# A change to a kernel

A Trainium2 kernel in raw Bass. Each change is traced through the code before it is run; then its result is given, and at the end why.

## The inputs

From the reference program:

~~~python
kernel_name = 'mk_xattn_ffn_d1_seqx_r4_6feb5a'
~~~

The reference program's inputs, by name, type and shape:

~~~text
x: float32 [4, 1024, 256]
ctx_1024: float32 [4, 154, 256]
mask_SxS2_bk0: bool [1024, 154]
L0_xattn_Wq: float32 [256, 256]
L0_xattn_bq: float32 [256]
L0_xattn_Wk: float32 [256, 256]
L0_xattn_bk: float32 [256]
L0_xattn_Wv: float32 [256, 256]
L0_xattn_bv: float32 [256]
L0_ffn_gate_w: float32 [16, 256]
L0_ffn_w_gate: float32 [16, 256, 128]
L0_ffn_w_up: float32 [16, 256, 128]
L0_ffn_w_down: float32 [16, 128, 256]
L0_ffn_sw_gate: float32 [256, 128]
L0_ffn_sw_up: float32 [256, 128]
L0_ffn_sw_down: float32 [128, 256]
~~~

## The kernel

This version passes the check below. Parts that the changes do not touch are left out, as marked.

~~~python
from contextlib import ExitStack
import concourse.bass as bass
from concourse import mybir
ALU = mybir.AluOpType
ACT = mybir.ActivationFunctionType
AX_X = mybir.AxisListType.X
F32 = mybir.dt.float32
F32R = mybir.dt.float32r
U32 = mybir.dt.uint32
U8 = mybir.dt.uint8
P = 128
LN_EPS = 1e-5
NORM_EPS = 1e-12
MASKED = -3e38
HI, LO = 0, 1
SPLIT_ACT = {'A0': 3, 'A1': 4, 'exps': 4, 'probs': 6, 'V3': 9, 't2_hi': 10, 'tanh_scores': 13, 'tanh1': 14, 'hidden': 16, 'end': 17}
SPLIT_DVE = {'A0': 3, 'A1': 4, 'exps': 4, 'probs': 4, 'V3': 4, 't2_hi': 4, 'tanh_scores': 12, 'tanh1': 14, 'hidden': 16, 'end': 17}
POOL_SPLIT = [4, 10]
TURN_C0 = 0
WARM = {'start': 16, 'attend': 14, 'turn_ln2': 24, 'logits': 16, 'turn_z': 6}
PE_AT = {'turn_x': (1.5, 1.5), 'scores': (3.5, 3.5), 'turn_p': (6.5, 6.5), 'attend': (8.5, 8.5), 'turn_ln2': (11.5, 11.5), 'logits': (13.5,), 'turn_z': (14.0,), 'turn_c': (15.5,)}
ACT_AT = {'t1_hi': (2.5, 2.5), 'exps': (4.5, 4.5), 'probs_hi': (7.5, 7.5), 't2_hi': (12.5, 12.5), 'read_z': (14.0,), 'tanh_scores': (14.5,), 'combine_rows': (16.5,)}
DVE_AT = {'ln1_stats': (0.5,), 'ln1_aggr': (0.5,), 'ln1_scale': (1.5, 1.5), 't1_lo': (2.5, 2.5), 'maxes': (4.5, 4.5), 'sum_reciprocal': (5.5,), 'probs_lo': (7.5, 7.5), 'residual': (9.5, 9.5), 'ln2_stats': (9.5,), 'ln2_aggr': (9.5,), 'ln2_scale': (10.5, 10.5), 't2_lo': (12.5, 12.5), 'sum_logits': (14.5,), 'top_eight': (15.5,), 'weights': (15.5,)}
POOL_AT = {'add_bias': (1.5,), 'ln1_std': (0.5,), 'ln2_std': (9.5,), 'inverse_norm': (10.5,)}
def xattn_moe_kernel(nc, x, ctx, mask, Wq, bq, Wk, bk, Wv, bv, gate_w, w_gate, w_up, w_down,
                     sw_gate, sw_up, sw_down, out):
    B, S, D = x.shape
    KEYS = ctx.shape[1]
    E, _, H = w_gate.shape
    TOK = 512
    TILES = TOK // P
    CHUNKS = B * S // TOK
    KD = D // P
    NE = E + 1
    TAIL = KEYS - P
    STACK = 96
    CKEYS = B * KEYS
    CT = -(-CKEYS // P)
    HALF = CKEYS // 2
    PAIRS = E // 2
    PLACES = 4
    WCOLS = 2 * KD * H + D
    UP0, DN0 = KD * H, 2 * KD * H
    SCALE = float(D) ** -0.5
    assert S == 2 * TOK and KD == 2 and H == P and 0 < TAIL <= 32 and E % 4 == 0 and NE % 2 == 1
    assert HALF <= 512 and CT * D + 2 * KD * CKEYS + D <= PLACES * 2 * TOK
    x_rows = x.rearrange("b s d -> (b s) d").rearrange("(c j p) d -> c p j d", p=P, j=TILES)
    c_rows = nc.dram_tensor("c_rows", [E, TOK], F32, kind="Internal").ap()
    out_rows = out.rearrange("b s d -> (b s) d").rearrange("(c j p) d -> c p j d", p=P, j=TILES)
    ctx_rows = ctx.rearrange("b s d -> (b s) d")
    with ExitStack() as stack:
        def sb(name, shape, dt=F32):
            return stack.enter_context(nc.sbuf_tensor(name, shape, dt))
        def sem(name):
            return stack.enter_context(nc.semaphore(name))
        W = sb("W", [P, NE, 2, WCOLS], F32R)
        A = sb("A", [P, B, KD, 2, KEYS], F32R)
        brow = sb("brow", [P, CKEYS])
        V = sb("V", [P, B, 2, D], F32R)
        Vtail = sb("Vtail", [STACK, B, D], F32R)
        G = sb("G", [P, KD, 2 * E], F32R)
# ... lines 62 to 66 left out
        xn = sb("xn", [P, TILES, D])
        xT = sb("xT", [P, 2, 2, KD, TOK], F32R)
        keepb = sb("keepb", [P, TILES, KEYS])
        att = sb("att", [P, TILES, KEYS])
        ptail = sb("ptail", [STACK, TOK], F32R)
        stats = sb("stats", [P, TILES, 6])
        meanvar = sb("meanvar", [P, TILES, 2])
        small = sb("small", [P, 12, TILES])
        var_eps, rstd, nmax, esum, rsum, rsq, nsq, inorm, ssum, srec = (small[:, i, :] for i in range(10))
        route = sb("route", [P, 4, TILES, E])
        z, score, rest, cw = (route[:, i] for i in range(4))
        top8 = sb("top8", [P, TILES, 8])
        cT = sb("cT", [P, TOK])
        cb = sb("cb", [P, PLACES, 2, TOK])
        hidden = sb("hidden", [P, 2, 2, TOK])
        ew = hidden[:, 0]
        h = hidden[:, 1]
        hs = sb("hs", [P, 2, 2, TOK], F32R)
        zT = sb("zT", [2 * E, TOK])
        STAGES = 3
        stage = sb("stage", [P, STAGES, WCOLS])
        cb_flat = cb[:].rearrange("p a b t -> p (a b t)")
        KD_KEYS = KD * CKEYS
        ctx_in = cb_flat[:, 0:CT * D].rearrange("p (t d) -> p t d", t=CT)
        wk_in = x2[:, 1, 0:KD, :]
        wq_in = x2[:, 0, 0:KD, :]
        wv_in = x2[:, 1, KD:2 * KD, :]
        ctxT = cb_flat[:, CT * D:CT * D + KD_KEYS].rearrange("p (k c) -> p k c", k=KD)
        wqT = hidden[:, 0, 0:KD, 0:D]
        KT = cb_flat[:, CT * D + KD_KEYS:CT * D + 2 * KD_KEYS].rearrange("p (k c) -> p k c", k=KD)
        bk_col = sb("bk_col", [P, KD])
        bq_col = sb("bq_col", [P, KD])
        bq_rep = hidden[:, 1, 0, 0:KD * P].rearrange("p (k m) -> p k m", k=KD)
        bv_row = hidden[0:1, 1, 1, 0:D]
        ones1 = sb("ones1", [1, P])
        gw_in = cb_flat[0:E, CT * D + 2 * KD_KEYS:CT * D + 2 * KD_KEYS + D]
        gw_n = zT[0:E, 0:D]
        gsq = sb("gsq", [E, 4])
        mask_in = cT[:].bitcast(U8)[:, 0:S // P * KEYS].rearrange("p (t k) -> p t k", k=KEYS)
        zero_keys = att[:, 0, :]
        def bank(name):
            return stack.enter_context(nc.psum_tensor(name, [P, 512], F32))
        gate_ps = [bank(f"gate_ps{i}") for i in range(2)]
        up_ps = [bank(f"up_ps{i}") for i in range(2)]
        y_ps = [bank(f"y_ps{i}") for i in range(2)]
        f_ps = [bank(f"f_ps{i}") for i in range(2)]
        v_ps = [up_ps, up_ps, gate_ps, gate_ps]
        (ctx_loaded, wk_loaded, wq_loaded, wv_loaded, bk_loaded, bq_loaded, gw_loaded, mask_loaded, x_loaded,
         stored, c_stored) = (
            sem(n) for n in ("ctx_loaded", "wk_loaded", "wq_loaded", "wv_loaded", "bk_loaded", "bq_loaded",
                             "gw_loaded", "mask_loaded", "x_loaded", "stored", "c_stored"))
        cb_loaded = [sem(f"cb_loaded{i}") for i in range(PLACES)]
        staged = [sem(f"staged{i}") for i in range(STAGES)]
        (consts_set, ctx_turned, ctxT_read, wq_turned, wqT_read, kt_made, kt_read, a_made, a_hi, a_lo, brow_made,
         brow_scaled, v_made, v_hi, v_lo, gate_summed, gate_inv, gate_scaled, gate_turned, gate_split,
         keep_set, pads_set, w_hi, w_lo, w_lo_pool) = (
            sem(n) for n in ("consts_set", "ctx_turned", "ctxT_read", "wq_turned", "wqT_read", "kt_made", "kt_read",
                             "a_made", "a_hi", "a_lo", "brow_made", "brow_scaled", "v_made", "v_hi", "v_lo",
                             "gate_summed", "gate_inv", "gate_scaled", "gate_turned", "gate_split", "keep_set",
                             "pads_set", "w_hi", "w_lo", "w_lo_pool"))
        (ln1_stats, ln1_rstd, ln1_done, t1_turned, t1_hi, t1_lo, bias_added, scored, lo_added, maxes, maxed, exped, rsummed, p_turned, p_hi, p_lo,
         attended, x2_made, ln2_stats, ln2_rstd, inv_norms, ln2_done, t2_turned, t2_hi, t2_lo, routed_z, z_read, z_turned, z_summed,
         tanh_z, scores_set, topped, rest_set, picked, combined, c_turned, c_read, bn_step, pool_step) = (
            sem(n) for n in ("ln1_stats", "ln1_rstd", "ln1_done", "t1_turned", "t1_hi", "t1_lo", "bias_added", "scored", "lo_added", "maxes", "maxed",
                             "exped", "rsummed", "p_turned", "p_hi", "p_lo", "attended", "x2_made", "ln2_stats",
                             "ln2_rstd", "inv_norms", "ln2_done", "t2_turned", "t2_hi", "t2_lo", "routed_z", "z_read", "z_turned",
                             "z_summed", "tanh_z", "scores_set", "topped", "rest_set", "picked", "combined",
                             "c_turned", "c_read", "bn_step", "pool_step"))
        (gate_done, up_done, tanh_done, silu_done, prod_done, h_done, h_hi, h_lo, down_done, y_half, y_added) = (
            sem(n) for n in ("gate_done", "up_done", "tanh_done", "silu_done", "prod_done", "h_done",
                             "h_hi", "h_lo", "down_done", "y_half", "y_added"))
        FREE = 2
        def upto(b, hf, per, k):
            return b * (2 * per) + (per * hf + k)
        def first_chunk(b, hf):
            return isinstance(b, int) and b == 0 and hf == 0
        def wait_apart(eng, *waits):
            counts = [n if isinstance(n, int) else eng.to_reg(n) for _, n in waits]
            eng.wait_ge(consts_set, 1)
            for (what, _), n in zip(waits, counts):
                eng.wait_ge(what, n)
        def take(steps, table, at, b, hf):
            for name, step in steps.items():
                for part, place in enumerate(table[name]):
                    if place == at:
                        step(b, hf, part)
        def pair_rows(pair):
            return c_rows[2 * pair:2 * pair + 2, :].rearrange("a t -> (a t)").partition_broadcast(P)
        def lo_split(e):
            if e in by_pool:
                return w_lo_pool, e - by_pool[0] + 1
            return w_lo, e + 1 - len([i for i in by_pool if i < e])
        def slot(hf, e):
            return (NE * hf + e) % 2
        def nxt(hf, e):
            return (hf, e) if e < NE else (hf + 1, e - NE)
        by_pool = range(*POOL_SPLIT)
        block = stack.enter_context(nc.Block())
        @block.sync
        def _(sp):
            sp.sem_inc(stored, 16 * FREE)
            sp.dma_start(ctx_in[:, 0:CT - 1, :], ctx_rows[0:(CT - 1) * P, :].rearrange("(t p) d -> p t d", p=P)) \
                .then_inc(ctx_loaded, 16)
            sp.dma_start(ctx_in[0:CKEYS - (CT - 1) * P, CT - 1, :], ctx_rows[(CT - 1) * P:CKEYS, :]) \
                .then_inc(ctx_loaded, 16)
            sp.dma_start(wk_in[:], Wk.rearrange("(k p) e -> p k e", p=P)).then_inc(wk_loaded, 16)
            sp.dma_start(wq_in, Wq.rearrange("(k p) e -> p k e", p=P)).then_inc(wq_loaded, 16)
            sp.dma_start(bk_col[:], bk.rearrange("(k p) -> p k", p=P), allow_slow_non_contiguous=True) \
                .then_inc(bk_loaded, 16)
            sp.dma_start(xin[:], x_rows[0]).then_inc(x_loaded, 16)
            sp.dma_start(wv_in, Wv.rearrange("(k p) e -> p k e", p=P)).then_inc(wv_loaded, 16)
            sp.dma_start(bv_row, bv.rearrange("(a d) -> a d", a=1)).then_inc(wv_loaded, 16)
            sp.dma_start(bq_col[:], bq.rearrange("(k p) -> p k", p=P), allow_slow_non_contiguous=True) \
                .then_inc(bq_loaded, 16)
            sp.dma_start(mask_in[:], mask.rearrange("(t p) k -> p t k", p=P)).then_inc(mask_loaded, 16)
            sp.dma_start(gw_in, gate_w).then_inc(gw_loaded, 16)
            for e in range(NE):
                if e >= STAGES:
                    sp.wait_ge(w_hi, e - STAGES + 1)
                    sp.wait_ge(*lo_split(e - STAGES))
                g, u, d = (sw_gate, sw_up, sw_down) if e == 0 else (w_gate[e - 1], w_up[e - 1], w_down[e - 1])
                s = stage[:, e % STAGES, :]
                sp.dma_start(s[:, 0:UP0].rearrange("p (k h) -> p k h", k=KD), g.rearrange("(k p) h -> p k h", p=P)) \
                    .then_inc(staged[e % STAGES], 16)
                sp.dma_start(s[:, UP0:DN0].rearrange("p (k h) -> p k h", k=KD), u.rearrange("(k p) h -> p k h", p=P)) \
                    .then_inc(staged[e % STAGES], 16)
                sp.dma_start(s[:, DN0:WCOLS], d).then_inc(staged[e % STAGES], 16)
            sp.wait_ge(x2_made, 2)
            sp.dma_start(xin[:], x_rows[1]).then_inc(x_loaded, 16)
            def spread(b, hf, pair):
                stored_c = (c_stored, upto(b, hf, 16, 16))
                if pair >= PLACES:
                    wait_apart(sp, (h_done, upto(b, hf, NE, 2 * (pair - PLACES) + 3 + FREE)))
                else:
                    wait_apart(sp, (h_done, upto(b, hf - 1, NE, 2 * (pair + PLACES) + 3 + FREE)), stored_c)
                sp.dma_start(cb[:, pair % PLACES].rearrange("p a t -> p (a t)"), pair_rows(pair)) \
                    .then_inc(cb_loaded[pair % PLACES], 16)
            def chunk(b, hf, load):
                for pair in range(PLACES, PAIRS):
                    spread(b, hf, pair)
                if load:
                    sp.wait_ge(x2_made, upto(b, hf, 2, 4))
                    sp.dma_start(xin[:], x_rows[b * 2 + (hf + 2)]).then_inc(x_loaded, 16)
                for pair in range(PLACES):
                    spread(b, hf + 1, pair)
                sp.wait_ge(y_added, upto(b, hf, 2, 2 + FREE))
                sp.dma_start(out_rows[b * 2 + hf], x2[:, hf]).then_inc(stored, 16)
            def last_stores():
                for q in range(2):
                    sp.wait_ge(y_added, 2 * CHUNKS + FREE - 1 + q)
                    sp.dma_start(out_rows[CHUNKS - 1, :, 2 * q:2 * q + 2, :], x2[:, 1, 2 * q:2 * q + 2, :]) \
                        .then_inc(stored, 16)
# ... lines 219 to 227 left out
        def _(pe):
            mm = nc.tensor.matmul
            def three_pass(ps, pairs, first, last):
                for i, ((lh, ll), (rh, rl)) in enumerate(pairs):
                    mm(ps, lh, rh, start=first and i == 0, stop=False)
                    mm(ps, lh, rl, start=False, stop=False)
                    ins = mm(ps, ll, rh, start=False, stop=last and i == len(pairs) - 1)
                return ins
            def keep_warm(step):
                for _ in range(WARM[step]):
                    nc.tensor.transpose(up_ps[0][:, 0:P], ident[:], ident[:])
# ... lines 239 to 254 left out
            def project():
# ... lines 256 to 268 left out
                for k in range(KD):
                    for n in range(2):
                        to = (y_ps if k == 0 else gate_ps)[n][:, 0:HALF]
                        for m in range(KD):
                            ins = mm(to, wqT[:, m, k * P:(k + 1) * P], KT[:, m, n * HALF:(n + 1) * HALF],
                                     start=m == 0, stop=m == KD - 1)
                        ins.then_inc(a_made, 1)
                    if k == 0:
                        pe.wait_ge(consts_set, 2)
# ... lines 278 to 283 left out
            def values(bb):
# ... lines 285 to 289 left out
                for t, (r0, n) in enumerate(((0, P), (P, TAIL))):
                    to = v_ps[bb][t][0:n, 0:D]
                    for k in range(KD):
                        mm(to, ctxT[:, k, bb * KEYS + r0:bb * KEYS + r0 + n], wv_in[:, k, :], start=k == 0,
                           stop=False)
                    ins = mm(to, ones1[0:1, 0:n], bv_row[0:1, :], start=False, stop=True)
                ins.then_inc(v_made, 1)
            def turn_router():
                pe.wait_ge(gate_scaled, 1)
                pe.wait_ge(a_lo, 2)
                for k in range(KD):
                    ins = nc.tensor.transpose(y_ps[0][:, k * E:(k + 1) * E], gw_n[:, k * P:(k + 1) * P],
                                              ident[0:E, 0:E])
                ins.then_inc(gate_turned, 1)
            def turn_ln(ready, turned, b, hf, k):
                if k == 0:
                    pe.wait_ge(ready, upto(b, hf, 2, 2))
                for j in range(TILES):
                    ins = nc.tensor.transpose(f_ps[k][:, j * P:(j + 1) * P], xn[:, j, k * P:(k + 1) * P], ident[:])
                ins.then_inc(turned, 1)
            def turn_x(b, hf, k):
                if k == 0 and not first_chunk(b, hf):
                    pe.wait_ge(c_read, upto(b, hf, 1, 0))
                turn_ln(ln1_done, t1_turned, b, hf, k)
            def turn_ln2(b, hf, k):
                turn_ln(ln2_done, t2_turned, b, hf, k)
            def scores(b, hf, q):
# ... lines 317 to 322 left out
                for j in (2 * q, 2 * q + 1):
                    to, c = f_ps[j % 2], slice(j * P, (j + 1) * P)
                    for k in range(KD):
                        mm(to[:, 0:2 * KEYS], xT[:, par, HI, k, c], A[:, bi, k].rearrange("p s q -> p (s q)"),
                           start=k == 0, stop=False)
                        ins = mm(to[:, 0:KEYS], xT[:, par, LO, k, c], A[:, bi, k, HI, :], start=False,
                                 stop=k == KD - 1)
                ins.then_inc(scored, 1)
            def turn_p(b, hf, q):
                if q == 0:
                    pe.wait_ge(exped, upto(b, hf, TILES, TILES))
                c0, n = ((0, P), (P, TAIL))[q]
                for j in range(TILES):
                    ins = nc.tensor.transpose(f_ps[q][0:n, j * P:(j + 1) * P], att[:, j, c0:c0 + n], ident[:])
                ins.then_inc(p_turned, 1)
            def attend(b, hf, q):
                if q == 0:
                    pe.wait_ge(p_hi, upto(b, hf, 3, 3))
                    pe.wait_ge(p_lo, upto(b, hf, 2, 2))
                par, bi = hf % 2, b + hf // 2
                for j in (2 * q, 2 * q + 1):
                    to = f_ps[q][:, (j % 2) * D:(j % 2 + 1) * D]
                    c = slice(j * P, (j + 1) * P)
                    three_pass(to, [((xT[:, par, HI, 0, c], xT[:, par, LO, 0, c]), (V[:, bi, HI, :], V[:, bi, LO, :]))],
                               first=True, last=False)
                    ins = mm(to, ptail[:, c], Vtail[:, bi, :], start=False, stop=True)
                ins.then_inc(attended, 1)
            def logits(b, hf, _):
                pe.wait_ge(t2_hi, upto(b, hf, 2, 2))
                pe.wait_ge(t2_lo, upto(b, hf, 2, 2))
                par = hf % 2
                for k in range(KD):
                    mm(f_ps[0][0:2 * E, :], G[:, k, :], xT[:, par, HI, k, :], start=k == 0, stop=False)
                for k in range(KD):
                    ins = mm(f_ps[0][0:E, :], G[:, k, 0:E], xT[:, par, LO, k, :], start=False, stop=k == KD - 1)
                ins.then_inc(routed_z, 1)
            def turn_z(b, hf, _):
                wait_apart(pe, (z_read, upto(b, hf, 1, 1)))
                for j in range(TILES):
                    ins = nc.tensor.transpose(f_ps[0][:, j * 2 * E:(j + 1) * 2 * E], zT[:, j * P:(j + 1) * P],
                                              ident[0:2 * E, 0:2 * E])
                ins.then_inc(z_turned, 1)
            def turn_c(b, hf, _):
                pe.wait_ge(combined, upto(b, hf, 1, 1))
                for j in range(TILES):
                    ins = nc.tensor.transpose(f_ps[1][0:E, j * P:(j + 1) * P], cw[:, j, :], ident[:])
                ins.then_inc(c_turned, 1)
            def gate_up(b, hf, e):
# ... lines 371 to 375 left out
                if hf == 0:
                    pe.wait_ge(w_hi, e + 1)
                    pe.wait_ge(*lo_split(e))
                for ps, col, free, done in ((gate_ps, 0, silu_done, gate_done), (up_ps, UP0, prod_done, up_done)):
                    pe.wait_ge(free, upto(b, hf, NE, e - 1 + FREE))
                    ins = three_pass(ps[i][:], [((W[:, e, HI, col + k * H:col + (k + 1) * H],
                                                  W[:, e, LO, col + k * H:col + (k + 1) * H]),
                                                 (xT[:, par, HI, k, :], xT[:, par, LO, k, :])) for k in range(KD)],
                                     first=True, last=True)
                    ins.then_inc(done, 1)
            def down(b, hf, e):
# ... lines 387 to 391 left out
                for j in range(TILES):
                    c = slice(j * P, (j + 1) * P)
                    ins = three_pass(y_ps[j // 2][:, (j % 2) * D:(j % 2 + 1) * D],
                                     [((hs[:, i, HI, c], hs[:, i, LO, c]),
                                       (W[:, e, HI, DN0:DN0 + D], W[:, e, LO, DN0:DN0 + D]))],
                                     first=e == 0 and j % 2 == 0, last=e == NE - 1 and j % 2 == 1)
                    if e == NE - 1 and j == 1:
                        ins.then_inc(y_half, 1)
                ins.then_inc(down_done, 1)
            def chunk(b, hf, front, last):
                for s in range(NE):
                    down(b, hf, s)
                    if front:
                        take(steps, PE_AT, s, b, hf + 1)
                    if s + 3 < NE or not last:
                        gate_up(b, hf, s + 3)
                    if front:
                        take(steps, PE_AT, s + .5, b, hf + 1)
# ... lines 410 to 449 left out
        def _(act):
            af = nc.scalar.activation
            def read_ctx():
                act.wait_ge(ctx_turned, 1)
                af(ctxT[:, 0, 0:4 * P], gate_ps[0][:], ACT.Copy).then_inc(ctxT_read, 1)
                af(ctxT[:, 0, 4 * P:CKEYS], up_ps[0][:, 0:CKEYS - 4 * P], ACT.Copy).then_inc(ctxT_read, 1)
            def read_keys():
                act.wait_ge(bk_loaded, 16)
                for m in range(KD):
                    for n in range(2):
                        act.wait_ge(kt_made, 2 * m + n + 1)
                        af(KT[:, m, n * HALF:(n + 1) * HALF], (y_ps if m == 0 else gate_ps)[n][:, 0:HALF],
                           ACT.Identity, bias=bk_col[:, m:m + 1]).then_inc(kt_read, 1)
            def a_hi_(k):
                for n in range(2):
                    act.wait_ge(a_made, 2 * k + n + 1)
                    af(A[:, 2 * n:2 * n + 2, k, HI, :],
                       (y_ps if k == 0 else gate_ps)[n][:, 0:HALF].rearrange("p (b q) -> p b q", b=2),
                       ACT.Copy, scale=SCALE).then_inc(a_hi, 1)
            def bias_row():
                for n in range(2):
                    act.wait_ge(brow_made, n + 1)
                    af(brow[:, n * HALF:(n + 1) * HALF], f_ps[n][:, 0:HALF], ACT.Copy, scale=SCALE) \
                        .then_inc(brow_scaled, 1)
            def v_hi_(bb):
                act.wait_ge(v_made, bb + 1)
                ps = v_ps[bb]
                af(V[:, bb, HI, :], ps[0][:, 0:D], ACT.Copy).then_inc(v_hi, 1)
                af(Vtail[0:TAIL, bb, :], ps[1][0:TAIL, 0:D], ACT.Copy).then_inc(v_hi, 1)
                af(Vtail[32:32 + TAIL, bb, :], ps[1][0:TAIL, 0:D], ACT.Copy).then_inc(v_hi, 1)
            def router_norms():
                act.wait_ge(gw_loaded, 16)
                af(gw_n, gw_in, ACT.Square, accum_out=gsq[:, 0:1]).then_inc(gate_summed, 1)
            def router_hi():
                act.wait_ge(gate_turned, 1)
                af(G[:, :, 0:E], y_ps[0][:, 0:KD * E].rearrange("p (k e) -> p k e", k=KD), ACT.Copy) \
                    .then_inc(gate_split, 1)
            split = []
            def split_upto(step):
                for e in range(len(split), SPLIT_ACT[step]):
                    split.append(e)
                    split_w(e)
            def split_w(e):
                act.wait_ge(staged[e % STAGES], 48 * (e // STAGES + 1))
                af(W[:, e, HI, :], stage[:, e % STAGES, :], ACT.Copy).then_inc(w_hi, 1)
            def turned_hi(turned, done, b, hf, k):
                act.wait_ge(turned, upto(b, hf, 2, k + 1))
                af(xT[:, hf % 2, HI, k, :], f_ps[k][:], ACT.Copy).then_inc(done, 1)
            def t1_hi_(b, hf, k):
                turned_hi(t1_turned, t1_hi, b, hf, k)
            def t2_hi_(b, hf, k):
                turned_hi(t2_turned, t2_hi, b, hf, k)
            def exps(b, hf, q):
                act.wait_ge(maxed, upto(b, hf, 2, q + 1))
                for j in (2 * q, 2 * q + 1):
                    af(att[:, j, :], att[:, j, :], ACT.Exp, bias=nmax[:, j:j + 1], accum_out=esum[:, j:j + 1]) \
                        .then_inc(exped, 1)
            def probs_hi(b, hf, q):
                act.wait_ge(p_turned, upto(b, hf, 2, q + 1))
                if q == 0:
                    af(xT[:, hf % 2, HI, 0, :], f_ps[0][:], ACT.Copy).then_inc(p_hi, 1)
                else:
                    af(ptail[0:TAIL, :], f_ps[1][0:TAIL, :], ACT.Copy).then_inc(p_hi, 1)
                    af(ptail[64:64 + TAIL, :], f_ps[1][0:TAIL, :], ACT.Copy).then_inc(p_hi, 1)
            def read_z(b, hf, _):
                act.wait_ge(routed_z, upto(b, hf, 1, 1))
                af(zT[:], f_ps[0][0:2 * E, :], ACT.Copy).then_inc(z_read, 1)
            def tanh_scores(b, hf, _):
                act.wait_ge(z_summed, upto(b, hf, 1, 1))
                act.wait_ge(inv_norms, upto(b, hf, 1, 1))
                for j in range(TILES):
                    ins = af(z[:, j, :], z[:, j, :], ACT.Tanh, scale=inorm[:, j:j + 1])
                ins.then_inc(tanh_z, 1)
            def combine_rows(b, hf, _):
                act.wait_ge(c_turned, upto(b, hf, 1, 1))
                if not first_chunk(b, hf):
                    act.wait_ge(c_stored, upto(b, hf, 16, 0))
                af(cT[0:E, :], f_ps[1][0:E, :], ACT.Copy).then_inc(c_read, 1)
                act.wait_ge(c_read, upto(b, hf, 1, 1))
                if not first_chunk(b, hf):
                    for done in cb_loaded:
                        act.wait_ge(done, upto(b, hf, 32, 0))
                act.dma_start(c_rows, cT[0:E, :]).then_inc(c_stored, 16)
            def first_spreads():
                act.wait_ge(c_stored, 16)
                for pair in range(PLACES):
                    act.dma_start(cb[:, pair].rearrange("p a t -> p (a t)"), pair_rows(pair)) \
                        .then_inc(cb_loaded[pair], 16)
            def tanh_gate(b, hf, e):
                hf, e = nxt(hf, e)
                i = slot(hf, e)
                act.wait_ge(gate_done, upto(b, hf, NE, e + 1))
                act.wait_ge(h_done, upto(b, hf, NE, e - 1 + FREE))
                af(ew[:, i, :], gate_ps[i][:], ACT.Tanh, scale=0.5).then_inc(tanh_done, 1)
            def hidden_hi(b, hf, e):
                hf, e = nxt(hf, e)
                i = slot(hf, e)
                act.wait_ge(h_done, upto(b, hf, NE, e + 1 + FREE))
                act.wait_ge(down_done, upto(b, hf, NE, e - 1 + FREE))
                af(hs[:, i, HI, :], h[:, i, :], ACT.Copy).then_inc(h_hi, 1)
            def chunk(b, hf, front, last):
                for s in range(NE):
                    if s + 2 < NE or not last:
                        tanh_gate(b, hf, s + 2)
                    if front:
                        take(steps, ACT_AT, s, b, hf + 1)
                    if s + 1 < NE or not last:
                        hidden_hi(b, hf, s + 1)
                    if front:
                        take(steps, ACT_AT, s + .5, b, hf + 1)
            steps = dict(t1_hi=t1_hi_, exps=exps, probs_hi=probs_hi, t2_hi=t2_hi_, read_z=read_z, tanh_scores=tanh_scores,
                         combine_rows=combine_rows)
            act.sem_inc(h_hi, FREE)
            read_ctx()
            read_keys()
            t1_hi_(0, 0, 0)
            t1_hi_(0, 0, 1)
            split_upto("A0")
            a_hi_(0)
            bias_row()
            split_upto("A1")
            a_hi_(1)
            act.wait_ge(pads_set, 2)
            v_hi_(0)
            router_norms()
            split_upto("exps")
            exps(0, 0, 0)
            v_hi_(1)
            exps(0, 0, 1)
            v_hi_(2)
            split_upto("probs")
            probs_hi(0, 0, 0)
            probs_hi(0, 0, 1)
            split_upto("V3")
            v_hi_(3)
            router_hi()
            split_upto("t2_hi")
            t2_hi_(0, 0, 0)
            t2_hi_(0, 0, 1)
            read_z(0, 0, 0)
            split_upto("tanh_scores")
            tanh_scores(0, 0, 0)
            tanh_gate(0, 0, 0)
            split_upto("tanh1")
            combine_rows(0, 0, 0)
            tanh_gate(0, 0, 1)
            first_spreads()
            split_upto("hidden")
            hidden_hi(0, 0, 0)
            split_upto("end")
            with act.Fori(0, B - 1) as b:
                chunk(b, 0, True, False)
                chunk(b, 1, True, False)
            chunk(B - 1, 0, True, False)
            chunk(B - 1, 1, False, True)
        @block.vector
        def _(dve):
            V_ = nc.vector
            def pads():
                dve.wait_ge(bq_loaded, 16)
                dve.wait_ge(consts_set, 1)
                for m in range(KD):
                    ins = V_.tensor_scalar(bq_rep[:, m, :], ident[:], 0.0, bq_col[:, m:m + 1], ALU.mult, ALU.add)
                ins.then_inc(consts_set, 1)
            def wqT_():
                for m in range(KD):
                    dve.wait_ge(wq_turned, m + 1)
                    V_.tensor_copy(wqT[:, m, :], f_ps[m][:, 0:D]).then_inc(wqT_read, 1)
            def read_ctx():
                dve.wait_ge(ctx_turned, 2)
                V_.tensor_copy(ctxT[:, 1, 0:4 * P], gate_ps[1][:]).then_inc(ctxT_read, 1)
                V_.tensor_copy(ctxT[:, 1, 4 * P:CKEYS], up_ps[1][:, 0:CKEYS - 4 * P]).then_inc(ctxT_read, 1)
            def a_lo_(k):
                for n in range(2):
                    dve.wait_ge(a_hi, 2 * k + n + 1)
                    V_.scalar_tensor_tensor(
                        out=A[:, 2 * n:2 * n + 2, k, LO, :],
                        in0=(y_ps if k == 0 else gate_ps)[n][:, 0:HALF].rearrange("p (b q) -> p b q", b=2),
                        scalar=SCALE, in1=A[:, 2 * n:2 * n + 2, k, HI, :].bitcast(F32),
                        op0=ALU.mult, op1=ALU.subtract).then_inc(a_lo, 1)
            def v_lo_(bb):
                dve.wait_ge(v_hi, 3 * bb + 3)
                ps = v_ps[bb]
                V_.tensor_tensor(V[:, bb, LO, :], ps[0][:, 0:D], V[:, bb, HI, :].bitcast(F32), ALU.subtract) \
                    .then_inc(v_lo, 1)
                V_.tensor_tensor(Vtail[64:64 + TAIL, bb, :], ps[1][0:TAIL, 0:D],
                                 Vtail[0:TAIL, bb, :].bitcast(F32), ALU.subtract).then_inc(v_lo, 1)
            def router_scaled():
                dve.wait_ge(gate_inv, 1)
                V_.tensor_scalar(gw_n, gw_in, gsq[:, 2:3], None, ALU.mult).then_inc(gate_scaled, 1)
            def router_lo():
                dve.wait_ge(gate_split, 1)
                V_.tensor_tensor(G[:, :, E:2 * E], y_ps[0][:, 0:KD * E].rearrange("p (k e) -> p k e", k=KD),
                                 G[:, :, 0:E].bitcast(F32), ALU.subtract).then_inc(gate_split, 1)
            def keep_mask():
                dve.wait_ge(mask_loaded, 16)
                dve.wait_ge(consts_set, 2)
                dve.wait_ge(keep_set, 2)
                for t in range(S // P):
                    ins = V_.copy_predicated(keep[:, t, :], mask_in[:, t, :], zero_keys)
                ins.then_inc(keep_set, 1)
                dve.wait_ge(keep_set, 3)
            split = []
            def split_upto(step):
                for e in range(len(split), SPLIT_DVE[step]):
                    split.append(e)
                    if e not in by_pool:
                        split_w(e)
            def split_w(e):
                dve.wait_ge(w_hi, e + 1)
                V_.tensor_tensor(W[:, e, LO, :], stage[:, e % STAGES, :], W[:, e, HI, :].bitcast(F32),
                                 ALU.subtract).then_inc(w_lo, 1)
            def ln_stats(src):
                for j in range(TILES):
                    ins = V_.bn_stats(stats[:, j, :], src[:, j, :])
                ins.then_inc(bn_step, 1)
            def ln_aggr(done, b, hf, first):
                wait_apart(dve, (bn_step, upto(b, hf, 2, 1 if first else 2)))
                for j in range(TILES):
                    ins = V_.bn_aggr(meanvar[:, j, :], stats[:, j, :])
                ins.then_inc(done, 1)
            def ln_scale(src, rstd_ready, done, b, hf, q):
                if q == 0:
                    dve.wait_ge(rstd_ready, upto(b, hf, 1, 1))
                for j in (2 * q, 2 * q + 1):
                    ins = V_.tensor_scalar(xn[:, j, :], src[:, j, :], meanvar[:, j, 0:1], rstd[:, j:j + 1],
                                           ALU.subtract, ALU.mult)
                ins.then_inc(done, 1)
            def ln1_stats_(b, hf, _):
                dve.wait_ge(x_loaded, upto(b, hf, 16, 16))
                ln_stats(xin)
            def ln1_aggr(b, hf, _):
                ln_aggr(ln1_stats, b, hf, True)
            def ln1_scale(b, hf, q):
                if q == 0 and not first_chunk(b, hf):
                    dve.wait_ge(t2_turned, upto(b, hf, 2, 0))
                ln_scale(xin, ln1_rstd, ln1_done, b, hf, q)
            def turned_lo(hi_done, done, b, hf, k):
                dve.wait_ge(hi_done, upto(b, hf, 2, k + 1))
                V_.tensor_tensor(xT[:, hf % 2, LO, k, :], f_ps[k][:], xT[:, hf % 2, HI, k, :].bitcast(F32),
                                 ALU.subtract).then_inc(done, 1)
            def t1_lo_(b, hf, k):
                turned_lo(t1_hi, t1_lo, b, hf, k)
            def t2_lo_(b, hf, k):
                turned_lo(t2_hi, t2_lo, b, hf, k)
            def mask_and_max(b, hf, q):
# ... lines 696 to 702 left out
                for j in (2 * q, 2 * q + 1):
                    ins = V_.tensor_tensor_reduce(att[:, j, :], f_ps[j % 2][:, 0:KEYS], att[:, j, :], 1.0, MASKED,
                                                  ALU.add, ALU.max, rsum[:, j:j + 1])
                ins.then_inc(maxes, 1)
                dve.wait_ge(maxes, upto(b, hf, 2, q + 1))
                V_.tensor_scalar(nmax[:, 2 * q:2 * q + 2], rsum[:, 2 * q:2 * q + 2], -1.0, None, ALU.mult) \
                    .then_inc(maxed, 1)
            def sum_reciprocal(b, hf, _):
                dve.wait_ge(exped, upto(b, hf, TILES, TILES))
                dve.wait_ge(maxed, upto(b, hf, 2, 2))
                V_.reciprocal(rsum, esum).then_inc(rsummed, 1)
            def probs_lo(b, hf, q):
                if q == 0:
                    dve.wait_ge(p_hi, upto(b, hf, 3, 1))
                    V_.tensor_tensor(xT[:, hf % 2, LO, 0, :], f_ps[0][:], xT[:, hf % 2, HI, 0, :].bitcast(F32),
                                     ALU.subtract).then_inc(p_lo, 1)
                else:
                    dve.wait_ge(p_hi, upto(b, hf, 3, 3))
                    V_.tensor_tensor(ptail[32:32 + TAIL, :], f_ps[1][0:TAIL, :], ptail[0:TAIL, :].bitcast(F32),
                                     ALU.subtract).then_inc(p_lo, 1)
            def residual(b, hf, q):
                if q == 0:
                    dve.wait_ge(rsummed, upto(b, hf, 1, 1))
                    dve.wait_ge(stored, upto(b, hf, 16, 16))
                dve.wait_ge(attended, upto(b, hf, 2, q + 1))
                for j in (2 * q, 2 * q + 1):
                    ins = V_.scalar_tensor_tensor(out=x2[:, hf % 2, j, :],
                                                  in0=f_ps[q][:, (j % 2) * D:(j % 2 + 1) * D],
                                                  scalar=rsum[:, j:j + 1], in1=xin[:, j, :],
                                                  op0=ALU.mult, op1=ALU.add)
                ins.then_inc(x2_made, 1)
            def ln2_stats_(b, hf, _):
                dve.wait_ge(x2_made, upto(b, hf, 2, 2))
                ln_stats(x2[:, hf % 2])
            def ln2_aggr(b, hf, _):
                ln_aggr(ln2_stats, b, hf, False)
            def ln2_scale(b, hf, q):
                ln_scale(x2[:, hf % 2], ln2_rstd, ln2_done, b, hf, q)
            def sum_logits(b, hf, _):
                dve.wait_ge(z_turned, upto(b, hf, 1, 1))
                V_.tensor_reduce(z, f_ps[0][:, 0:TILES * 2 * E].rearrange("p (j t e) -> p j e t", j=TILES, t=2),
                                 AX_X, ALU.add).then_inc(z_summed, 1)
            def top_eight(b, hf, _):
                dve.wait_ge(tanh_z, upto(b, hf, 1, 1))
                V_.tensor_scalar(score, z, 0.5, 0.5, ALU.mult, ALU.add).then_inc(scores_set, 1)
                wait_apart(dve, (scores_set, upto(b, hf, 1, 1)))
                for j in range(TILES):
                    ins = V_.max(top8[:, j, :], score[:, j, :])
                ins.then_inc(topped, 1)
                wait_apart(dve, (topped, upto(b, hf, 1, 1)))
                for j in range(TILES):
                    V_.match_replace(rest[:, j, :], top8[:, j, :], score[:, j, :], 0.0).then_inc(rest_set, 1)
                V_.tensor_reduce(ssum, top8[:], AX_X, ALU.add).then_inc(rest_set, 1)
            def weights(b, hf, _):
                dve.wait_ge(rest_set, upto(b, hf, TILES + 1, TILES + 1))
                V_.tensor_tensor(cw, score, rest, ALU.subtract).then_inc(picked, 1)
                V_.reciprocal(srec, ssum).then_inc(picked, 1)
                dve.wait_ge(picked, upto(b, hf, 2, 2))
                for j in range(TILES):
                    ins = V_.tensor_scalar(cw[:, j, :], cw[:, j, :], srec[:, j:j + 1], 0.5, ALU.mult, ALU.mult)
                ins.then_inc(combined, 1)
            def silu_up(b, hf, e):
                hf, e = nxt(hf, e)
                i = slot(hf, e)
                dve.wait_ge(tanh_done, upto(b, hf, NE, e + 1))
                V_.scalar_tensor_tensor(out=ew[:, i, :], in0=ew[:, i, :], scalar=1.0, in1=gate_ps[i][:],
                                        op0=ALU.add, op1=ALU.mult).then_inc(silu_done, 1)
                dve.wait_ge(silu_done, upto(b, hf, NE, e + 1 + FREE))
                dve.wait_ge(up_done, upto(b, hf, NE, e + 1))
                V_.tensor_tensor(ew[:, i, :], ew[:, i, :], up_ps[i][:], ALU.mult).then_inc(prod_done, 1)
            def hidden_lo(b, hf, e):
                hf, e = nxt(hf, e)
                i = slot(hf, e)
                dve.wait_ge(h_hi, upto(b, hf, NE, e + 1 + FREE))
                V_.tensor_tensor(hs[:, i, LO, :], h[:, i, :], hs[:, i, HI, :].bitcast(F32), ALU.subtract) \
                    .then_inc(h_lo, 1)
            def add_y(b, hf):
                for q in range(2):
                    if q == 0:
                        dve.wait_ge(y_half, upto(b, hf, 1, 1))
                    else:
                        dve.wait_ge(down_done, upto(b, hf, NE, NE + FREE))
                    v = x2[:, hf, 2 * q:2 * q + 2, :].rearrange("p j d -> p (j d)")
                    V_.tensor_tensor(v, v, y_ps[q][:], ALU.add).then_inc(y_added, 1)
            def chunk(b, hf, front, last):
                for s in range(NE):
                    if s + 2 < NE or not last:
                        silu_up(b, hf, s + 2)
                    if front:
                        take(steps, DVE_AT, s, b, hf + 1)
                    if s + 1 < NE or not last:
                        hidden_lo(b, hf, s + 1)
                    if front:
                        take(steps, DVE_AT, s + .5, b, hf + 1)
                add_y(b, hf)
# ... lines 798 to 848 left out
            silu_up(0, 0, 1)
            split_upto("hidden")
            hidden_lo(0, 0, 0)
            split_upto("end")
# ... lines 853 to 858 left out
        def _(pool):
            pg = nc.gpsimd
            def setup():
                pg.memset(ident[:], 0.0).then_inc(pool_step, 1)
                pg.memset(minus_half[:], -0.5)
                pg.memset(ones1[:], 1.0)
                pool.wait_ge(pool_step, 1)
                pg.affine_select(out=ident[:], in_=ident[:], compare_op=ALU.not_equal, fill=1.0, base=0,
                                 pattern=[[-1, P]], channel_multiplier=1).then_inc(consts_set, 1)
            def zeros():
                pg.memset(zero_keys, 0.0).then_inc(keep_set, 1)
                pg.memset(keep[:], MASKED).then_inc(keep_set, 1)
                pg.memset(Vtail[:].bitcast(U32), 0).then_inc(pads_set, 1)
                pg.memset(ptail[:].bitcast(U32), 0).then_inc(pads_set, 1)
            def gate_norm():
                pool.wait_ge(gate_summed, 1)
                pg.tensor_scalar(gsq[:, 1:2], gsq[:, 0:1], 1.0, NORM_EPS ** 2, ALU.mult, ALU.max) \
                    .then_inc(pool_step, 1)
                pool.wait_ge(pool_step, 2)
                pg.tensor_tensor(gsq[:, 2:3], gsq[:, 1:2], minus_half[0:E, 0:1], ALU.pow).then_inc(gate_inv, 1)
            def inverse_std(stats_ready, done, b, hf):
                wait_apart(pool, (stats_ready, upto(b, hf, 1, 1)))
                pg.tensor_scalar(var_eps, meanvar[:, :, 1], LN_EPS, 1.0, ALU.add, ALU.mult).then_inc(std_step, 1)
                first = stats_ready is ln1_stats
                pool.wait_ge(std_step, upto(b, hf, 2, 1 if first else 2))
                pg.tensor_tensor(rstd, var_eps, minus_half[:], ALU.pow).then_inc(done, 1)
            def add_bias(b, hf, _):
                if first_chunk(b, hf):
                    pool.wait_ge(keep_set, 3)
                    pool.wait_ge(brow_scaled, 2)
                else:
                    pool.wait_ge(maxes, upto(b, hf, 2, 0))
                bi = b + hf // 2
                pg.tensor_tensor(keepb[:], keep[:, (hf % 2) * TILES:(hf % 2 + 1) * TILES, :],
                                 brow[:, bass.ds(bi * KEYS, KEYS)].unsqueeze(1).broadcast_to([P, TILES, KEYS]),
                                 ALU.add).then_inc(bias_added, 1)
            def split_w(e):
                pool.wait_ge(w_hi, e + 1)
                pg.tensor_tensor(W[:, e, LO, :], stage[:, e % STAGES, :], W[:, e, HI, :].bitcast(F32),
                                 ALU.subtract).then_inc(w_lo_pool, 1)
            def ln1_std(b, hf, _):
                inverse_std(ln1_stats, ln1_rstd, b, hf)
            def ln2_std(b, hf, _):
                inverse_std(ln2_stats, ln2_rstd, b, hf)
            def inverse_norm(b, hf, _):
                pool.wait_ge(ln2_rstd, upto(b, hf, 1, 1))
                pg.tensor_tensor(rsq, rstd, rstd, ALU.mult).then_inc(norm_step, 1)
                pool.wait_ge(norm_step, upto(b, hf, 3, 1))
                pg.tensor_tensor(nsq, rsq, meanvar[:, :, 1], ALU.mult).then_inc(norm_step, 1)
                wait_apart(pool, (norm_step, upto(b, hf, 3, 2)))
                pg.tensor_scalar(nsq, nsq, 4.0 * D, 4.0 * NORM_EPS ** 2, ALU.mult, ALU.max).then_inc(norm_step, 1)
                pool.wait_ge(norm_step, upto(b, hf, 3, 3))
                pg.tensor_tensor(inorm, nsq, minus_half[:], ALU.pow).then_inc(inv_norms, 1)
            def weighted(b, hf, e):
                hf, e = nxt(hf, e)
                i = slot(hf, e)
                if e == 0:
                    wait_apart(pool, (prod_done, upto(b, hf, NE, 1 + FREE)), (h_hi, upto(b, hf, NE, FREE - 1)),
                               (h_lo, upto(b, hf, NE, FREE - 1)))
                    pg.tensor_scalar(h[:, i, :], ew[:, i, :], 0.5, 1.0, ALU.mult, ALU.mult).then_inc(h_done, 1)
                else:
                    pool.wait_ge(prod_done, upto(b, hf, NE, e + 1 + FREE))
                    pool.wait_ge(h_hi, upto(b, hf, NE, e - 1 + FREE))
                    pool.wait_ge(h_lo, upto(b, hf, NE, e - 1 + FREE))
                    pair = (e - 1) // 2
                    pool.wait_ge(cb_loaded[pair % PLACES], upto(b, hf, 32, 16 * (pair // PLACES + 1)))
                    pg.tensor_tensor(h[:, i, :], ew[:, i, :], cb[:, pair % PLACES, (e - 1) % 2, :], ALU.mult) \
                        .then_inc(h_done, 1)
            def chunk(b, hf, front, last):
                for s in range(NE):
                    if s + 1 < NE or not last:
                        weighted(b, hf, s + 1)
                    if front:
                        take(steps, POOL_AT, s + .5, b, hf + 1)
            std_step, norm_step = sem("std_step"), sem("norm_step")
            steps = dict(add_bias=add_bias, ln1_std=ln1_std, ln2_std=ln2_std, inverse_norm=inverse_norm)
            pool.sem_inc(h_done, FREE)
# ... lines 936 to 950 left out
_INS = ['x', 'ctx_1024', 'mask_SxS2_bk0', 'L0_xattn_Wq', 'L0_xattn_bq', 'L0_xattn_Wk', 'L0_xattn_bk',
        'L0_xattn_Wv', 'L0_xattn_bv', 'L0_ffn_gate_w', 'L0_ffn_w_gate', 'L0_ffn_w_up', 'L0_ffn_w_down',
        'L0_ffn_sw_gate', 'L0_ffn_sw_up', 'L0_ffn_sw_down']
def kernel(**inputs):
# ... lines 955 to 959 left out
    for name in _INS:
        a = _np.ascontiguousarray(inputs[name])
        arrays[f"in_{name}_dram"] = a
        args.append(nc.dram_tensor(f"in_{name}_dram", a.shape, mybir.dt.from_np(a.dtype), kind="ExternalInput").ap())
    out = nc.dram_tensor("out_0_dram", arrays["in_x_dram"].shape, F32, kind="ExternalOutput").ap()
    xattn_moe_kernel(nc, *args, out)
    r = _run(nc, [arrays], core_ids=[0])
    return r.results[0]["out_0_dram"]
~~~

## The check

Each version is built for the chip and then run in the instruction-level simulator with its race detector on. The run must end, and the outputs must be finite and agree with the reference within bounds. A version can fail by a data race, a semaphore race, a deadlock, NaN or inf, wrong values, a read of memory that it has not written, or a refusal by the build. The simulator fills memory that was never written with NaN and refuses most reads of bytes that still belong to an earlier tile.

## Change 1, to the kernel above

~~~diff
--- before.py
+++ after.py
@@ -13,6 +13,8 @@
 NORM_EPS = 1e-12
 MASKED = -3e38
 HI, LO = 0, 1
+STAGE_OF = (0, 1, 2, 3, 4, 0, 1, 2, 0, 5, 6, 7, 1, 2, 0, 1, 2)
+IN_HIDDEN, IN_CB = (3, 4), (5, 6, 7)
 SPLIT_ACT = {'A0': 3, 'A1': 4, 'exps': 4, 'probs': 6, 'V3': 9, 't2_hi': 10, 'tanh_scores': 13, 'tanh1': 14, 'hidden': 16, 'end': 17}
 SPLIT_DVE = {'A0': 3, 'A1': 4, 'exps': 4, 'probs': 4, 'V3': 4, 't2_hi': 4, 'tanh_scores': 12, 'tanh1': 14, 'hidden': 16, 'end': 17}
 POOL_SPLIT = [4, 10]
@@ -97,7 +99,7 @@
         bk_col = sb("bk_col", [P, KD])
         bq_col = sb("bq_col", [P, KD])
         bq_rep = hidden[:, 1, 0, 0:KD * P].rearrange("p (k m) -> p k m", k=KD)
-        bv_row = hidden[0:1, 1, 1, 0:D]
+        bv_row = hidden[0:1, 1, 1, TOK - D:TOK]
         ones1 = sb("ones1", [1, P])
         gw_in = cb_flat[0:E, CT * D + 2 * KD_KEYS:CT * D + 2 * KD_KEYS + D]
         gw_n = zT[0:E, 0:D]
@@ -116,7 +118,7 @@
             sem(n) for n in ("ctx_loaded", "wk_loaded", "wq_loaded", "wv_loaded", "bk_loaded", "bq_loaded",
                              "gw_loaded", "mask_loaded", "x_loaded", "stored", "c_stored"))
         cb_loaded = [sem(f"cb_loaded{i}") for i in range(PLACES)]
-        staged = [sem(f"staged{i}") for i in range(STAGES)]
+        staged = [sem(f"staged{i}") for i in range(max(STAGE_OF) + 1)]
         (consts_set, ctx_turned, ctxT_read, wq_turned, wqT_read, kt_made, kt_read, a_made, a_hi, a_lo, brow_made,
          brow_scaled, v_made, v_hi, v_lo, gate_summed, gate_inv, gate_scaled, gate_turned, gate_split,
          keep_set, pads_set, w_hi, w_lo, w_lo_pool) = (
@@ -152,6 +154,12 @@
                         step(b, hf, part)
         def pair_rows(pair):
             return c_rows[2 * pair:2 * pair + 2, :].rearrange("a t -> (a t)").partition_broadcast(P)
+        def staging(e):
+            if STAGE_OF[e] in IN_HIDDEN:
+                return hidden[:, IN_HIDDEN.index(STAGE_OF[e])].rearrange("p b t -> p (b t)")[:, 0:WCOLS]
+            if STAGE_OF[e] in IN_CB:
+                return cb[:, IN_CB.index(STAGE_OF[e])].rearrange("p a t -> p (a t)")[:, 0:WCOLS]
+            return stage[:, STAGE_OF[e], :]
         def lo_split(e):
             if e in by_pool:
                 return w_lo_pool, e - by_pool[0] + 1
@@ -181,16 +189,21 @@
             sp.dma_start(mask_in[:], mask.rearrange("(t p) k -> p t k", p=P)).then_inc(mask_loaded, 16)
             sp.dma_start(gw_in, gate_w).then_inc(gw_loaded, 16)
             for e in range(NE):
-                if e >= STAGES:
-                    sp.wait_ge(w_hi, e - STAGES + 1)
-                    sp.wait_ge(*lo_split(e - STAGES))
+                before = [i for i in range(e) if STAGE_OF[i] == STAGE_OF[e]]
+                if before:
+                    sp.wait_ge(w_hi, before[-1] + 1)
+                    sp.wait_ge(*lo_split(before[-1]))
+                elif STAGE_OF[e] in IN_HIDDEN:
+                    sp.wait_ge(a_made, 4)
+                elif STAGE_OF[e] in IN_CB:
+                    sp.wait_ge(v_made, B)
                 g, u, d = (sw_gate, sw_up, sw_down) if e == 0 else (w_gate[e - 1], w_up[e - 1], w_down[e - 1])
-                s = stage[:, e % STAGES, :]
+                s = staging(e)
                 sp.dma_start(s[:, 0:UP0].rearrange("p (k h) -> p k h", k=KD), g.rearrange("(k p) h -> p k h", p=P)) \
-                    .then_inc(staged[e % STAGES], 16)
+                    .then_inc(staged[STAGE_OF[e]], 16)
                 sp.dma_start(s[:, UP0:DN0].rearrange("p (k h) -> p k h", k=KD), u.rearrange("(k p) h -> p k h", p=P)) \
-                    .then_inc(staged[e % STAGES], 16)
-                sp.dma_start(s[:, DN0:WCOLS], d).then_inc(staged[e % STAGES], 16)
+                    .then_inc(staged[STAGE_OF[e]], 16)
+                sp.dma_start(s[:, DN0:WCOLS], d).then_inc(staged[STAGE_OF[e]], 16)
             sp.wait_ge(x2_made, 2)
             sp.dma_start(xin[:], x_rows[1]).then_inc(x_loaded, 16)
             def spread(b, hf, pair):
@@ -490,8 +503,8 @@
                     split.append(e)
                     split_w(e)
             def split_w(e):
-                act.wait_ge(staged[e % STAGES], 48 * (e // STAGES + 1))
-                af(W[:, e, HI, :], stage[:, e % STAGES, :], ACT.Copy).then_inc(w_hi, 1)
+                act.wait_ge(staged[STAGE_OF[e]], 48 * STAGE_OF[:e + 1].count(STAGE_OF[e]))
+                af(W[:, e, HI, :], staging(e), ACT.Copy).then_inc(w_hi, 1)
             def turned_hi(turned, done, b, hf, k):
                 act.wait_ge(turned, upto(b, hf, 2, k + 1))
                 af(xT[:, hf % 2, HI, k, :], f_ps[k][:], ACT.Copy).then_inc(done, 1)
@@ -531,6 +544,7 @@
                         act.wait_ge(done, upto(b, hf, 32, 0))
                 act.dma_start(c_rows, cT[0:E, :]).then_inc(c_stored, 16)
             def first_spreads():
+                act.wait_ge(*lo_split(max(e for e in range(NE) if STAGE_OF[e] in IN_CB)))
                 act.wait_ge(c_stored, 16)
                 for pair in range(PLACES):
                     act.dma_start(cb[:, pair].rearrange("p a t -> p (a t)"), pair_rows(pair)) \
@@ -589,6 +603,7 @@
             read_z(0, 0, 0)
             split_upto("tanh_scores")
             tanh_scores(0, 0, 0)
+            act.wait_ge(*lo_split(4))
             tanh_gate(0, 0, 0)
             split_upto("tanh1")
             combine_rows(0, 0, 0)
@@ -657,7 +672,7 @@
                         split_w(e)
             def split_w(e):
                 dve.wait_ge(w_hi, e + 1)
-                V_.tensor_tensor(W[:, e, LO, :], stage[:, e % STAGES, :], W[:, e, HI, :].bitcast(F32),
+                V_.tensor_tensor(W[:, e, LO, :], staging(e), W[:, e, HI, :].bitcast(F32),
                                  ALU.subtract).then_inc(w_lo, 1)
             def ln_stats(src):
                 for j in range(TILES):
@@ -894,7 +909,7 @@
                                  ALU.add).then_inc(bias_added, 1)
             def split_w(e):
                 pool.wait_ge(w_hi, e + 1)
-                pg.tensor_tensor(W[:, e, LO, :], stage[:, e % STAGES, :], W[:, e, HI, :].bitcast(F32),
+                pg.tensor_tensor(W[:, e, LO, :], staging(e), W[:, e, HI, :].bitcast(F32),
                                  ALU.subtract).then_inc(w_lo_pool, 1)
             def ln1_std(b, hf, _):
                 inverse_std(ln1_stats, ln1_rstd, b, hf)
~~~

### Trace

1. The diff in order.
   - `STAGE_OF`, `IN_HIDDEN` and `IN_CB` give experts 0..16 eight places: 0-2 in `stage`, 3-4 in `hidden`, 5-7 in `cb`.
   - `bv_row` moves to columns 256:512 of `hidden[0:1, 1, 1]`.
   - `staged` grows from 3 to 8 semaphores.
   - `staging(e)` returns a 768-column view.
   - The sync loop waits on the previous user of a place, on `a_made` 4, or on `v_made` 4.
   - ACT's `split_w` uses the new counts.
   - `first_spreads` waits for `lo_split(11)`.
   - ACT waits for `lo_split(4)` before `tanh_gate(0, 0, 0)`.
   - DVE and Pool `split_w` read `staging(e)`.

2. Shapes. WCOLS = 2·2·128 + 256 = 768, and each `hidden[:, i]` or `cb[:, i]` holds 2·512 = 1024 fp32, so 0:768 fits. Slices up to UP0 = 256, DN0 = 512 and 768 match. All views are contiguous SBUF over 128 partitions, legal for DMA, ACT, DVE and Pool. No SBUF is added, and five more semaphores bring the total to roughly 100.

3. Staged counts. Place 0 serves e = 0, 5, 8, 14, and ACT waits 48, 96, 144, 192. Place 1 serves 1, 6, 12, 15; place 2 serves 2, 7, 13, 16. Places 3 to 7 serve one expert each, wait 48. Can increments of two experts mix? For e = 5 sync waits `w_hi` 1 and `w_lo` 1; that `w_hi` follows the full 48. For e = 14, `before[-1]` is 8, giving `w_hi` 9 and `w_lo_pool` 5. For e = 16 it is 13, giving `w_hi` 14 and `w_lo` 14 − 6 = 8. Each refill follows both readers, and counts cannot mix.

4. Does e = 3 overwrite `wqT`, which occupies flat 0:256 and 512:768 of `hidden[:, 0]`? Its readers are the A matmuls, whose fourth group increments `a_made` to 4, and sync waits for 4. Covered.

5. Does e = 4 overwrite `bq_rep` at flat 0:256 of `hidden[:, 1]`? The bias-row matmuls are in left-out lines. The printed `if k == 0: pe.wait_ge(consts_set, 2)` and ACT's order `a_hi_(0)`, `bias_row()`, `a_hi_(1)` place them before the k = 1 groups. The tensor-engine page says matmuls complete in program order, so `a_made` 4 covers them as far as the printed lines show. The moved `bv_row` is at flat 768:1024, outside 0:768, and is loaded under that same name before `values`. It still lies in `h` slot 1, whose first writer is `weighted` for e = 1.

6. `cb` places. They cover flat 0:768, 1024:1792, 2048:2816. A uses two batches per half, so B = 4, and `read_ctx` needs CKEYS above 512, giving CT = 5. `ctx_in` is 0:1280, `ctxT` follows, then `KT`. `gw_in` starts at 1280 + 4·CKEYS, at least 3328, outside every place. `ctxT` is last read by `values(3)`, whose increment is `v_made` 4. `KT` is read by `project`, and the `a_made` 4 wait came earlier on the same sync queue. So e = 9, 10, 11 load after those reads.

7. Can the new waits close a cycle? ACT blocks at `split_upto("A1")` on e = 3, which needs `a_made` 4. The k = 1 groups write `gate_ps`, drained by `read_keys`, and `a_hi_(0)` and `bias_row` also precede e = 3 on ACT. Nothing printed makes those matmuls need a later ACT step. ACT blocks on e = 9 at `split_upto("t2_hi")`, after `v_hi_(3)`; `values(3)` needs `gate_ps` from `values(2)`, drained by `v_hi_(2)` and its DVE partner, both earlier. The PE, DVE and Pool prologue order is left out, so a cycle through it cannot be excluded fully; none appears in print.

8. First `ew` write, `tanh_gate(0, 0, 0)`, against e = 3. ACT read that place earlier, and the `w_lo_pool` 1 that it waits for follows Pool's wait for `w_hi` 5, which covers that read. DVE's read is `w_lo` 4, but the added wait is `lo_split(4)` = `w_lo_pool` 1, a different expert. Is DVE's read ordered? `tanh_scores` just before waits `z_summed` 1, from DVE's `sum_logits`. `SPLIT_DVE` puts e = 3 at `A1`, whose name and place in the table precede the scores. ScalarE and VectorE queues are strict FIFO, as the PSUM page states, so the read precedes that increment. The call order is in left-out DVE lines, but the table points one way.

9. First `h` write against e = 4. `weighted` on Pool waits `prod_done`, which follows DVE's `silu_up`, which follows `tanh_done`, which follows ACT's wait for `w_lo_pool` 1. ACT's read is ordered through Pool's `w_hi` 5. The added wait therefore orders the Pool read itself by a semaphore chain.

10. `first_spreads` refills `cb[:, 0]`, `cb[:, 1]`, `cb[:, 2]`. `lo_split(11)` is `w_lo` 12 − 6 = 6, which covers DVE's e = 10 and 11, and through their `w_hi` waits ACT's reads of e = 9, 10, 11. But e = 9 belongs to Pool: its count is `w_lo_pool` 6. Does anything order Pool's read of `cb[:, 0]` before the spread of pair 0?

11. Other waits: e = 13 at `tanh1` implies only `w_lo_pool` 4, and e = 14, implying 5, is split after `first_spreads`. Neither reaches 6. There is also `tanh_scores`, which waits `inv_norms` 1 from Pool's `inverse_norm`. If Pool runs `split_w(9)` before `inverse_norm`, the read is ordered: the GPSIMD page makes cores start the next instruction after finishing their share, and an instruction completes when all eight are done. Each core's e = 9 share then precedes its `inverse_norm` share. If the split comes later, the spread can overtake it, a race. That order is in the left-out Pool lines.

12. Later `cb` refills wait on `h_done`, hence after `weighted` has used the place; `weighted` waits `cb_loaded`. Expert 15 waits `w_lo` 7 for e = 12, done by DVE at `tanh1`; no cycle there. `first_spreads` waiting on `w_lo` 6 depends on the DVE splits grouped at `tanh_scores`, earlier than the combine it follows.

13. Weighing. No printed line shows a fault. The riskiest access is the spread into `cb[:, 0]` over Pool's read of e = 9, closed by `inv_norms` if Pool splits first; next is the `ew` write over e = 3, closed by `z_summed`. The forecast is a pass, with a data race at `cb[:, 0]` as the main alternative.

Verdict before the run: it passes the check (chance of passing: 66 in 100).

### Result

The version passed the check.

## Why change 1 passed

A near version failed with a data race:

~~~text
RaceCondition: Single-core race (core 0)
WRITE(hidden) without proper synchronization with prior op READ(hidden) which is PE instruction #64, but this WRITE is only synchronized with PE instructions through #58. The current op is SDMA packets on HWDGE queue of SP (qSPDynamicHW) engines 0,1,2,3,4,5,6,7,8,9,10,11,12,13,14,15 (#25 on engine 0).
Prior Instruction I-405 :  PE Matmult out=[dt.float32@up_ps1_set:[[512, 26], [1, 256]]] in=[dt.float32@hidden_set+1536:[[2048, 1], [1, 256]], dt.float32@ones1_set:[[128, 1], [1, 26]]] start_tensor_calc=False stop_tensor_calc=True tile_size=(32, 32) tile_position=(0, 0)  update:S[v_made]++1
[cut]
~~~

From that version to this one:

~~~diff
--- before.py
+++ after.py
@@ -100,5 +100,5 @@
         bq_col = sb("bq_col", [P, KD])
         bq_rep = hidden[:, 1, 0, 0:KD * P].rearrange("p (k m) -> p k m", k=KD)
-        bv_row = hidden[0:1, 1, 1, 0:D]
+        bv_row = hidden[0:1, 1, 1, TOK - D:TOK]
         ones1 = sb("ones1", [1, P])
         gw_in = cb_flat[0:E, CT * D + 2 * KD_KEYS:CT * D + 2 * KD_KEYS + D]
~~~

The place where the change could most easily have broken is `bv_row`. Staging place 4 is `hidden[:, 1]` flattened and cut to `0:WCOLS`, with WCOLS = 768. Within `hidden` that is elements 1024 to 1791. For e = 4 sync waits only for `a_made` 4, which orders its loads after the A matmuls. The value matmuls, which end each batch with `mm(to, ones1[0:1, 0:n], bv_row[0:1, :], ...)`, come later on PE and increment `v_made`.

At its old address `bv_row` was elements 1536 to 1791, the last 256 of the place. The near version's message shows this: the matmul I-405 reads `hidden_set+1536`, updates `v_made`, and is PE instruction #64, while the SP write is synchronized only through #58. The overlapped columns 512:768 are filled by the `s[:, DN0:WCOLS]` load, so that load is likely the write.

The passing version differs in one line. `hidden[0:1, 1, 1, TOK - D:TOK]` puts the row at elements 1792 to 2047, past the place, so `a_made` 4 is enough for e = 4. The rule, from the message and the code, is that a DMA write must be ordered after every earlier read of the bytes it covers.

On a chip. No chip run of this version is shown, and a pass in the simulator leaves that open.

The trace in hindsight. Step 5 decided it: "outside 0:768" is the fact that closes the risk, since `bv_row` is at flat 768:1024 of `hidden[:, 1]`. Step 13 ranked another access as riskiest.

Step 5 also rested on left-out lines of `project` for the readers of `bq_rep`, and of `values` for the wait on `wv_loaded`. Steps 7, 8 and 11 rested on left-out PE, DVE and Pool prologue order. The pass settles, for the simulator's race detector, the doubt of steps 10 and 11 over Pool's read of expert 9 in `cb[:, 0]`, and the possible cycle of step 7. It does not print which Pool line orders that read.

To carry over. When a borrowed buffer becomes a DMA target, list every view that shares its bytes with each view's last reader, and check that the load's wait comes after that reader or that the ranges are disjoint in elements.
